# Layer-norm statistics of the residual rows: fused sum on VectorE, centred squares on ScalarE

A Trainium2 kernel in raw Bass, reviewed for correctness before it was run.

## The reference

~~~python
import numpy as np
import jax
import jax.numpy as jnp
def _softmax(x, axis=-1):
    return jax.nn.softmax(x, axis=axis)
def _gelu(x):
    return jax.nn.gelu(x, approximate=True)
def _silu(x):
    return jax.nn.silu(x)
def _sigmoid(x):
    return jax.nn.sigmoid(x)
def _layernorm(x, axis=-1, eps=1e-05):
    m = jnp.mean(x, axis=axis, keepdims=True)
    v = jnp.var(x, axis=axis, keepdims=True)
    return (x - m) / jnp.sqrt(v + eps)
def _scatter_add(tgt, idx, src, axis=0):
    return tgt.at[idx].add(src)
def _segment_sum(src, seg, n):
    return jax.ops.segment_sum(src, seg, n)
kernel_name = 'mk_gnn_resnorm_d1_gnn_r8_53576c'
def setup_inputs(seed: int=0):
    np.random.seed(seed)
    _w = jnp.asarray
    def _rec_inputs():
        import jax
        import jax.numpy as jnp
        _gk = jax.random.key(seed)
        x = -0.0003713 + 1 * jax.random.normal(jax.random.fold_in(_gk, 1), (6250, 128), jnp.float32)
        src = jax.random.randint(jax.random.fold_in(_gk, 2), (200000,), 0, 6250, jnp.int32)
        dst = jnp.minimum((6250 * jax.random.uniform(jax.random.fold_in(_gk, 3), (200000,)) ** 2.0).astype(jnp.int32), 49999)
        _o = jnp.argsort(dst, stable=True)
        src = src[_o]
        dst = dst[_o]
        edge_attr_128 = 2.93046e-05 + 1.00006 * jax.random.normal(jax.random.fold_in(_gk, 12), (200000, 128), jnp.float32)
        return (x, src, dst, edge_attr_128)
    x, src, dst, edge_attr_128 = _rec_inputs()
    def _L0_gnn_setup():
        import jax, jax.numpy as jnp
        import numpy as np
        N = 12500
        E = 80000
        V_IN = 128
        U_IN = 64
        HID = 128
        B = 128
        key = jax.random.key(seed)
        ks = jax.random.split(key, 9)
        x = jax.random.normal(ks[0], (N, V_IN), dtype=jnp.float32)
        edge_index = jax.random.randint(ks[1], (2, E), 0, N, dtype=jnp.int64)
        edge_attr = jax.random.normal(ks[2], (E, HID), dtype=jnp.float32)
        u = jax.random.normal(ks[3], (B, U_IN), dtype=jnp.float32)
        batch = jnp.sort(jax.random.randint(ks[4], (N,), 0, B, dtype=jnp.int64))
        fan_in1 = V_IN + HID + U_IN
        W1 = jax.random.normal(ks[5], (fan_in1, HID), dtype=jnp.float32) / np.sqrt(fan_in1)
        b1 = jnp.zeros((HID,), dtype=jnp.float32)
        W2 = jax.random.normal(ks[6], (HID, HID), dtype=jnp.float32) / np.sqrt(HID)
        b2 = jnp.zeros((HID,), dtype=jnp.float32)
        return {'x': x, 'edge_index': edge_index, 'edge_attr': edge_attr, 'u': u, 'batch': batch, 'W1': W1, 'b1': b1, 'W2': W2, 'b2': b2}
    _L0_gnn_all = _L0_gnn_setup()
    _L0_gnn_in = {k: v for k, v in _L0_gnn_all.items() if k in ('u', 'W1', 'b1', 'W2', 'b2')}
    del _L0_gnn_all
    return {'x': x, 'src': src, 'dst': dst, 'edge_attr_128': edge_attr_128, 'L0_gnn_u': _L0_gnn_in['u'], 'L0_gnn_W1': _L0_gnn_in['W1'], 'L0_gnn_b1': _L0_gnn_in['b1'], 'L0_gnn_W2': _L0_gnn_in['W2'], 'L0_gnn_b2': _L0_gnn_in['b2']}
def reference(x, src, dst, edge_attr_128, L0_gnn_u, L0_gnn_W1, L0_gnn_b1, L0_gnn_W2, L0_gnn_b2):
    import jax
    import jax.numpy as jnp
    def _L0_gnn_ref(x, edge_index, edge_attr, u, batch, W1, b1, W2, b2):
        import jax, jax.numpy as jnp
        import numpy as np
        N = 12500
        E = 80000
        V_IN = 128
        U_IN = 64
        HID = 128
        B = 128
        col = edge_index[1]
        agg = jax.ops.segment_sum(edge_attr, col, num_segments=x.shape[0])
        h = jnp.concatenate([x, agg, u[batch]], axis=1)
        h = jax.nn.relu(h @ W1 + b1)
        return h @ W2 + b2
    edge_index = jnp.stack([src, dst])
    batch0 = jnp.zeros((6250,), jnp.int32)
    x = _layernorm(x + _L0_gnn_ref(x, edge_index, edge_attr_128, L0_gnn_u, batch0, L0_gnn_W1, L0_gnn_b1, L0_gnn_W2, L0_gnn_b2), axis=-1)
    return x
_drawn_inputs = setup_inputs
def setup_inputs(seed=0):
    import zlib
    import numpy as np
    out = dict(_drawn_inputs(seed))
    spreads = {'L0_gnn_b1': (0.0, 0.1), 'L0_gnn_b2': (0.0, 0.1)}
    factors = {}
    for name, (base, spread) in spreads.items():
        noise = np.random.default_rng([zlib.crc32(name.encode()), seed]).standard_normal(out[name].shape)
        drawn = base * np.exp(spread * noise) if base else spread * noise
        out[name] = jnp.asarray(drawn.astype(out[name].dtype))
    for name, factor in factors.items():
        out[name] = (out[name] * factor).astype(out[name].dtype)
    return out
~~~

## The kernel before

This version passed the check below.

~~~python
import concourse.bass as bass
from concourse import mybir
from contextlib import ExitStack
F32 = mybir.dt.float32
I32 = mybir.dt.int32
ALU = mybir.AluOpType
ACT = mybir.ActivationFunctionType
AX = mybir.AxisListType
P = 128
EPS = 1e-5
RUN = 2
WIN = RUN * P
SPAN = 32
TILES = P // SPAN
COLS = 96
GROUPS = 2
WINS = GROUPS * TILES
STEP = WINS * WIN
SLOTS = 8
PAD = 1 << 20
def residual_gnn_layer(nc, x, dst, edge_attr, u, w1, b1, w2, b2, out):
    nodes, feats = x.shape
    edges = edge_attr.shape[0]
    ufeats = u.shape[1]
    full = edges // STEP
    steps = full + 1
    rest = edges - full * STEP
    rest_wins = rest // WIN
    rest_parts = (rest - rest_wins * WIN) // RUN
    assert feats == P and steps <= P and rest and rest % RUN == 0 and PAD > nodes
    rounds = full // SLOTS
    assert full == rounds * SLOTS + 1
    sweeps = -(-nodes // SPAN)
    pair = 2 * P
    blocks = nodes // pair
    last_parts = (nodes - blocks * pair) // 2
    assert nodes == blocks * pair + 2 * last_parts and last_parts
    early = blocks // rounds
    assert early * rounds == blocks and early <= SLOTS // 2
    width = nodes + COLS + SPAN
    edge_full = edge_attr[0:full * STEP, :].rearrange("(s w p r) f -> s p w (r f)", w=WINS, p=P, r=RUN)
    edge_rest = edge_attr[full * STEP:full * STEP + rest_wins * WIN, :].rearrange("(w p r) f -> p w (r f)", p=P, r=RUN)
    edge_last = edge_attr[full * STEP + rest_wins * WIN:edges, :].rearrange("(p r) f -> p (r f)", r=RUN)
    x_full = x[0:blocks * pair, :].rearrange("(b p r) f -> p b (r f)", p=P, r=2)
    x_last = x[blocks * pair:nodes, :].rearrange("(p r) f -> p (r f)", r=2)
    out_full = out[0:blocks * pair, :].rearrange("(b p r) f -> p b (r f)", p=P, r=2)
    out_last = out[blocks * pair:nodes, :].rearrange("(p r) f -> p (r f)", r=2)
    ctx = ExitStack()
    with ctx:
        def sb(name, shape, dt=F32):
            return ctx.enter_context(nc.sbuf_tensor(name, shape, dt))
        def pb(name, shape):
            return ctx.enter_context(nc.psum_tensor(name, shape, F32))
        def sem(name):
            return ctx.enter_context(nc.semaphore(name))
        slots = sb("slots", [P, SLOTS, WINS, RUN * feats])
        tail = sb("tail", [P, WINS, RUN * feats])
        dst_int = sb("dst_int", [steps, WINS, WIN], I32)
        dst_f = sb("dst_f", [steps, WINS, WIN])
        dst_real = sb("dst_real", [steps, WINS, WIN])
        low = sb("low", [steps, WINS])
        high = sb("high", [steps, WINS])
        group_low = sb("group_low", [steps, GROUPS])
        group_high = sb("group_high", [steps, GROUPS])
        bad = sb("bad", [steps, 4, WINS])
        bad_count = sb("bad_count", [steps, 1])
        good = sb("good", [P, 1])
        offset = sb("offset", [steps, WINS])
        row_src = sb("row_src", [steps, GROUPS, TILES, SPAN])
        flag = sb("flag", [1, 1], I32)
        bases = sb("bases", [1, GROUPS, steps], I32)
        edge_node = sb("edge_node", [P, steps, WINS * RUN])
        row_node = sb("row_node", [P, steps, GROUPS])
        iota_int = sb("iota_int", [P, P], I32)
        iota = sb("iota", [P, P])
        iota_span = sb("iota_span", [P, SPAN])
        ident = sb("ident", [P, P])
        ones = sb("ones", [P, P])
        hot = [sb(f"hot{i}", [P, WINS * RUN, SPAN]) for i in range(2)]
        row_hot = [sb(f"row_hot{i}", [P, GROUPS, COLS]) for i in range(2)]
        rows = [sb(f"rows{i}", [P, GROUPS, feats]) for i in range(2)]
        agg_t = sb("agg_t", [P, width])
        x_sb = sb("x_sb", [P, blocks + 1, pair])
        x_t = sb("x_t", [P, blocks + 1, pair])
        w1x = sb("w1x", [P, feats])
        w1a = sb("w1a", [P, feats])
        w1u = sb("w1u", [ufeats, feats])
        w2_sb = sb("w2_sb", [P, feats])
        u_col = sb("u_col", [ufeats, 1])
        b1_col = sb("b1_col", [P, 1])
        bias = sb("bias", [P, 1])
        b2_row = sb("b2_row", [1, feats])
        b2_all = sb("b2_all", [P, feats])
        z = x_sb[:, :, :].rearrange("p b (r f) -> p b r f", r=2)
        hid = [sb(f"hid{i}", [P, pair]) for i in range(2)]
        stats = sb("stats", [P, 2, 2, 6])
        moments = sb("moments", [P, blocks + 1, 2, 2])
        var_eps = sb("var_eps", [P, blocks + 1, 2])
        minus_half = sb("minus_half", [P, 2])
        rstd = sb("rstd", [P, blocks + 1, 2])
        shift = sb("shift", [P, blocks + 1, 2])
        rows_ps = [pb(f"rows_ps{i}", [P, GROUPS, 256]) for i in range(2)]
        cols_ps = [pb(f"cols_ps{i}", [P, GROUPS, 256]) for i in range(2)]
        t_ps = [pb(f"t_ps{i}", [P, 4, P]) for i in range(2)]
        hid_ps = pb("hid_ps", [P, 512])
        y_ps = pb("y_ps", [P, 2, 256])
        edges_in = [sem(f"edges_in{j}") for j in range(SLOTS)]
        tail_zero = sem("tail_zero")
        tail_in = sem("tail_in")
        dst_pad = sem("dst_pad")
        dst_in = sem("dst_in")
        x_in = sem("x_in")
        w_in = sem("w_in")
        iota_made = sem("iota_made")
        ident_made = sem("ident_made")
        ones_made = sem("ones_made")
        agg_zero = sem("agg_zero")
        prep = sem("prep")
        bad_counted = sem("bad_counted")
        bad_summed = sem("bad_summed")
        flag_made = sem("flag_made")
        local_made = sem("local_made")
        row_src_made = sem("row_src_made")
        ids_turned = sem("ids_turned")
        ids_copied = sem("ids_copied")
        bases_turned = sem("bases_turned")
        bases_made = sem("bases_made")
        u_done = sem("u_done")
        bias_made = sem("bias_made")
        b2_spread = sem("b2_spread")
        b2_made = sem("b2_made")
        hot_made = sem("hot_made")
        row_hot_made = sem("row_hot_made")
        level1_done = sem("level1_done")
        rows_copied = sem("rows_copied")
        level2_done = sem("level2_done")
        added0 = sem("added0")
        added1 = sem("added1")
        x_turned = sem("x_turned")
        x_copied = sem("x_copied")
        x_plus_b2 = sem("x_plus_b2")
        hid_done = sem("hid_done")
        hid_made = sem("hid_made")
        y_done = sem("y_done")
        z_made = sem("z_made")
        stats_made = sem("stats_made")
        moments_made = sem("moments_made")
        eps_added = sem("eps_added")
        half_made = sem("half_made")
        rstd_made = sem("rstd_made")
        shift_made = sem("shift_made")
        normed = sem("normed")
        out_stored = sem("out_stored")
        block = ctx.enter_context(nc.Block())
        def block_parts(b):
            return P if b < blocks else last_parts
        def more_sweeps(eng, sweep):
            eng.wait_ge(flag_made, 1)
            enough = eng.value_load(flag[0:1, 0:1], min_val=0, max_val=1)
            with eng.If(enough < 1):
                with eng.Fori(1, sweeps) as k:
                    sweep(k)
        def fills(j):
            return rounds + (1 if j == 0 else 0)
        @block.sync
        def _(sp):
            def load(j, s):
                sp.dma_start(slots[:, j, :, :], edge_full[s]).then_inc(edges_in[j], 16)
            def sweep(k):
                if not isinstance(k, int):
                    sp.wait_ge(level1_done, k * steps)
                for j in range(SLOTS):
                    load(j, j)
                with sp.Fori(0, rounds - 1) as r:
                    for j in range(SLOTS):
                        sp.wait_ge(level1_done, r * SLOTS + (j + 1) + k * steps)
                        load(j, (r + 1) * SLOTS + j)
                sp.wait_ge(level1_done, k * steps + (full - SLOTS))
                load(0, full - 1)
            sp.wait_ge(dst_pad, 1)
            sp.dma_start(dst_int[0:full, :, :], dst[0:full * STEP].rearrange("(s w e) -> s w e", w=WINS, e=WIN)).then_inc(dst_in, 16)
            sp.dma_start(dst_int[full:steps, :, :].rearrange("s w e -> s (w e)")[:, 0:rest],
                         dst[full * STEP:edges].rearrange("(s e) -> s e", s=1)).then_inc(dst_in, 16)
            sweep(0)
            sp.wait_ge(tail_zero, 1)
            if rest_wins:
                sp.dma_start(tail[:, 0:rest_wins, :], edge_rest).then_inc(tail_in, 16)
            if rest_parts:
                sp.dma_start(tail[0:rest_parts, rest_wins, :], edge_last).then_inc(tail_in, 16)
            more_sweeps(sp, sweep)
        tail_loads = 16 * (bool(rest_wins) + bool(rest_parts))
        @block.gpsimd
        def _(pool):
            nc.gpsimd.memset(dst_int[:, :, :], PAD).then_inc(dst_pad, 1)
            nc.gpsimd.iota(iota_int[:, :], [[1, P]], base=0, channel_multiplier=0).then_inc(iota_made, 1)
            nc.gpsimd.memset(ones[:, :], 1.0).then_inc(ones_made, 1)
            pool.wait_ge(ones_made, 1)
            nc.gpsimd.affine_select(out=ident[:, :], in_=ones[:, :], compare_op=ALU.is_equal, fill=0.0,
                                    base=0, pattern=[[-1, P]], channel_multiplier=1).then_inc(ident_made, 1)
            nc.gpsimd.memset(agg_t[:, :], 0.0).then_inc(agg_zero, 1)
            nc.gpsimd.memset(tail[:, :, :], 0.0).then_inc(tail_zero, 1)
            nc.gpsimd.memset(minus_half[:, :], -0.5).then_inc(half_made, 1)
            pool.wait_ge(x_in, 32)
            pool.wait_ge(b2_made, 1)
            def add_b2(b):
                n = P if not isinstance(b, int) else block_parts(b)
                pool.wait_ge(x_turned, b + 1)
                xv = x_sb[0:n, bass.ds(b, 1), :].rearrange("p o (r f) -> p (o r) f", r=2)
                nc.gpsimd.tensor_tensor(xv, xv, b2_all[0:n, :].unsqueeze(1).broadcast_to([n, 2, feats]),
                                        ALU.add).then_inc(x_plus_b2, 1)
            with pool.Fori(0, blocks) as b:
                add_b2(b)
            add_b2(blocks)
            for b in range(1):
                pool.wait_ge(eps_added, 1)
                nc.gpsimd.tensor_tensor(rstd[:, :, :], var_eps[:, :, :],
                                        minus_half[:, 0:1].unsqueeze(1).broadcast_to([P, blocks + 1, 2]),
                                        ALU.pow).then_inc(rstd_made, 1)
        @block.scalar
        def _(act):
            act.dma_start(w1x[:, :], w1[0:feats, :]).then_inc(w_in, 16)
            act.dma_start(w1a[:, :], w1[feats:2 * feats, :]).then_inc(w_in, 16)
            act.dma_start(w1u[:, :], w1[2 * feats:2 * feats + ufeats, :]).then_inc(w_in, 16)
            act.dma_start(w2_sb[:, :], w2).then_inc(w_in, 16)
            act.dma_start(u_col[:, :], u[0:1, :].rearrange("a c -> c a")).then_inc(w_in, 16)
            act.dma_start(b1_col[:, :], b1.rearrange("(c a) -> c a", a=1)).then_inc(w_in, 16)
            act.dma_start(b2_row[:, :], b2.rearrange("(a c) -> a c", a=1)).then_inc(w_in, 16)
            act.dma_start(x_sb[:, 0:blocks, :], x_full).then_inc(x_in, 16)
            act.dma_start(x_sb[0:last_parts, blocks, :], x_last).then_inc(x_in, 16)
            act.wait_ge(u_done, 1)
            nc.scalar.activation(bias[:, :], hid_ps[:, 0:1], ACT.Identity, bias=b1_col[:, :]).then_inc(bias_made, 1)
            act.wait_ge(b2_spread, 1)
            nc.scalar.activation(b2_all[:, :], y_ps[:, 0, 0:feats], ACT.Copy).then_inc(b2_made, 1)
            def copy_rows(i, s, k):
                act.wait_ge(level1_done, k * steps + (s + 1))
                if not (isinstance(s, int) and isinstance(k, int) and s < 2):
                    act.wait_ge(level2_done, k * steps + (s - 1))
                nc.scalar.activation(rows[i][:, :, :], rows_ps[i][:, :, 0:feats], ACT.Copy).then_inc(rows_copied, 1)
            def copy_x(b):
                act.wait_ge(x_turned, b + 1)
                n = P if not isinstance(b, int) else block_parts(b)
                o = x_t[:, bass.ds(b, 1), 0:2 * n].rearrange("f o (p r) -> f (o r) p", r=2)
                nc.scalar.activation(o, hid_ps[:, 0:2 * n].rearrange("f (r p) -> f r p", r=2), ACT.Copy).then_inc(x_copied, 1)
            def sweep(k):
                first = isinstance(k, int)
                for i in range(2):
                    copy_rows(i, i, k)
                    if first and i == 1:
                        pass
                for i in range(2, SLOTS):
                    copy_rows(i % 2, i, k)
                    if first and i % 4 == 1 and (i - 1) // 4 - 1 < 0:
                        pass
                with act.Fori(1, rounds) as r:
                    for j in range(SLOTS):
                        copy_rows(j % 2, r * SLOTS + j, k)
                copy_rows((full - 1) % 2, full - 1, k)
                copy_rows(full % 2, full, k)
            act.wait_ge(bias_made, 1)
            with act.Fori(0, blocks) as b:
                copy_x(b)
            copy_x(blocks)
            sweep(0)
            more_sweeps(act, sweep)
            def relu(b):
                i = 0
                act.wait_ge(hid_done, b + 1)
                n = P if not isinstance(b, int) else block_parts(b)
                act.wait_ge(y_done, b)
                nc.scalar.activation(hid[i][:, 0:2 * n], hid_ps[:, 0:2 * n], ACT.Relu, bias=bias[:, :]).then_inc(hid_made, 1)
            with act.Fori(0, blocks) as b:
                relu(b)
            relu(blocks)
            def normalise(b):
                n = P if not isinstance(b, int) else block_parts(b)
                for r in range(2):
                    last = nc.scalar.activation(z[0:n, bass.ds(b, 1), r, :], z[0:n, bass.ds(b, 1), r, :], ACT.Identity,
                                                scale=rstd[0:n, bass.ds(b, 1), r], bias=shift[0:n, bass.ds(b, 1), r])
                last.then_inc(normed, 1)
            act.wait_ge(rstd_made, 1)
            act.wait_ge(shift_made, 1)
            with act.Fori(0, blocks) as b:
                normalise(b)
                act.wait_ge(normed, b + 1)
                act.dma_start(out_full[:, bass.ds(b, 1), :], z[:, bass.ds(b, 1), :, :].rearrange("p o r f -> p o (r f)")).then_inc(out_stored, 16)
            normalise(blocks)
            act.wait_ge(normed, blocks + 1)
            act.dma_start(out_last, z[0:last_parts, blocks, :, :].rearrange("p r f -> p (r f)")).then_inc(out_stored, 16)
            act.wait_ge(out_stored, 16 * (blocks + 1))
        @block.vector
        def _(dve):
            V = nc.vector
            count = [0]
            def then(ins):
                count[0] += 1
                ins.then_inc(prep, 1)
                dve.wait_ge(prep, count[0])
            dve.wait_ge(iota_made, 1)
            V.tensor_copy(iota[:, :], iota_int[:, :]).then_inc(iota_made, 1)
            V.tensor_copy(iota_span[:, :], iota_int[:, 0:SPAN]).then_inc(iota_made, 1)
            dve.wait_ge(iota_made, 3)
            dve.wait_ge(dst_in, 32)
            then(V.tensor_copy(dst_f[:, :, :], dst_int[:, :, :]))
            V.tensor_reduce(low[:, :], dst_f[:, :, :], AX.X, ALU.min)
            then(V.scalar_tensor_tensor(dst_real[:, :, :], dst_f[:, :, :], float(PAD), dst_f[:, :, :], ALU.is_lt, ALU.mult))
            then(V.tensor_reduce(high[:, :], dst_real[:, :, :], AX.X, ALU.max))
            then(V.tensor_scalar(bad[:, 0, :], low[:, :], 0.0, None, ALU.is_lt))
            then(V.tensor_scalar(low[:, :], low[:, :], float(nodes - 1), None, ALU.min))
            V.tensor_reduce(group_low[:, :], low[:, :].rearrange("s (g t) -> s g t", g=GROUPS), AX.X, ALU.min)
            V.tensor_reduce(group_high[:, :], high[:, :].rearrange("s (g t) -> s g t", g=GROUPS), AX.X, ALU.max)
            V.tensor_scalar(bad[:, 1, :], high[:, :], float(nodes), None, ALU.is_ge)
            then(V.tensor_tensor(bad[:, 2, :], high[:, :], low[:, :], ALU.subtract))
            V.tensor_scalar(bad[:, 2, :], bad[:, 2, :], float(SPAN), None, ALU.is_ge)
            V.memset(bad[:, 3, :], 0.0)
            then(V.tensor_tensor(group_high[:, :], group_high[:, :], group_low[:, :], ALU.subtract))
            then(V.tensor_scalar(bad[:, 3, 0:GROUPS], group_high[:, :], float(COLS), None, ALU.is_ge))
            V.tensor_reduce(bad_count[:, :], bad[:, :, :], AX.XY, ALU.add).then_inc(bad_counted, 1)
            dve.wait_ge(bad_summed, 1)
            then(V.tensor_scalar(good[:, :], t_ps[0][:, 0, 0:1], 0.0, None, ALU.is_equal))
            V.tensor_copy(flag[:, :], good[0:1, :]).then_inc(flag_made, 1)
            V.tensor_scalar(low[:, :], low[:, :], good[0:steps, :], None, ALU.mult)
            then(V.tensor_scalar(group_low[:, :], group_low[:, :], good[0:steps, :], None, ALU.mult))
            V.tensor_tensor(offset[:, :].rearrange("s (g t) -> s g t", g=GROUPS), low[:, :].rearrange("s (g t) -> s g t", g=GROUPS),
                            group_low[:, :].unsqueeze(2).broadcast_to([steps, GROUPS, TILES]), ALU.subtract)
            then(V.tensor_tensor(dst_real[:, :, :], dst_f[:, :, :], low[:, :].unsqueeze(2).broadcast_to([steps, WINS, WIN]), ALU.subtract))
            V.tensor_tensor(row_src[:, :, :, :].rearrange("s g t j -> s (g t) j"),
                            offset[:, :].unsqueeze(2).broadcast_to([steps, WINS, SPAN]),
                            iota[0:steps, 0:SPAN].unsqueeze(1).broadcast_to([steps, WINS, SPAN]), ALU.add).then_inc(local_made, 1)
            for q in range(WINS * RUN // 4):
                dve.wait_ge(ids_turned, q + 1)
                V.tensor_copy(edge_node[:, :, 4 * q:4 * q + 4].rearrange("p s c -> p c s"), t_ps[q % 2][:, :, 0:steps]).then_inc(ids_copied, 1)
            dve.wait_ge(bases_turned, 1)
            V.tensor_copy(row_node[:, :, :].rearrange("p s g -> p g s"), t_ps[0][:, 0:GROUPS, 0:steps])
            V.tensor_copy(bases[:, :, :], t_ps[1][0:1, 0:GROUPS, 0:steps]).then_inc(bases_made, 1)
            dve.wait_ge(bases_made, 1)
            dve.wait_ge(agg_zero, 1)
            def make_hot(i, s, k):
                known = isinstance(s, int) and isinstance(k, int)
                if not (known and s < 2):
                    dve.wait_ge(level1_done, k * steps + (s - 1))
                V.tensor_tensor(hot[i][:, :, :],
                                edge_node[:, bass.ds(s, 1), :].rearrange("p o c -> p (o c)").unsqueeze(2).broadcast_to([P, WINS * RUN, SPAN]),
                                iota_span[:, :].unsqueeze(1).broadcast_to([P, WINS * RUN, SPAN]), ALU.is_equal).then_inc(hot_made, 1)
                if not (known and s < 2):
                    dve.wait_ge(level2_done, k * steps + (s - 1))
                V.tensor_tensor(row_hot[i][:, :, :],
                                row_node[:, bass.ds(s, 1), :].rearrange("p o g -> p (o g)").unsqueeze(2).broadcast_to([P, GROUPS, COLS]),
                                iota[:, 0:COLS].unsqueeze(1).broadcast_to([P, GROUPS, COLS]), ALU.is_equal).then_inc(row_hot_made, 1)
            def add_cols(i, s, k):
                dve.wait_ge(level2_done, k * steps + (s + 1))
                known = isinstance(s, int) and isinstance(k, int)
                for g, (mine, other) in enumerate(((added0, added1), (added1, added0))):
                    if isinstance(k, int):
                        base = dve.value_load(bases[0:1, g, bass.ds(s, 1)], min_val=0, max_val=nodes - 1)
                    else:
                        base = k * SPAN
                    at = agg_t[:, bass.ds(base, COLS)]
                    if not (known and s == 0 and g == 0):
                        dve.wait_ge(other, k * steps + (s + g))
                    V.tensor_tensor(at, at, cols_ps[i][:, g, 0:COLS], ALU.add).then_inc(mine, 1)
            def sweep(k):
                if not isinstance(k, int):
                    dve.wait_ge(hot_made, k * steps)
                    V.tensor_scalar(iota_span[:, :], iota_span[:, :], float(SPAN), None, ALU.add).then_inc(iota_made, 1)
                    dve.wait_ge(iota_made, k + 3)
                make_hot(0, 0, k)
                make_hot(1, 1, k)
                add_cols(0, 0, k)
                for j in range(1, SLOTS):
                    make_hot((j + 1) % 2, j + 1, k)
                    add_cols(j % 2, j, k)
                with dve.Fori(1, rounds) as r:
                    for j in range(SLOTS):
                        make_hot((j + 1) % 2, r * SLOTS + (j + 1), k)
                        add_cols(j % 2, r * SLOTS + j, k)
                make_hot(full % 2, full, k)
                add_cols((full - 1) % 2, full - 1, k)
                add_cols(full % 2, full, k)
            sweep(0)
            more_sweeps(dve, sweep)
            def residual(b):
                n = P if not isinstance(b, int) else block_parts(b)
                dve.wait_ge(y_done, b + 1)
                dve.wait_ge(x_plus_b2, b + 1)
                zb = z[0:n, bass.ds(b, 1), :, :].rearrange("p o r f -> p (o r) f")
                V.tensor_tensor(zb, y_ps[0:n, :, 0:feats], x_sb[0:n, bass.ds(b, 1), :].rearrange("p o (r f) -> p (o r) f", r=2),
                                ALU.add).then_inc(z_made, 1)
                dve.wait_ge(z_made, b + 1)
                for r in range(2):
                    last = V.bn_stats(stats[0:n, 0, r, :], z[0:n, bass.ds(b, 1), r, :].rearrange("p o f -> p (o f)"))
                last.then_inc(stats_made, 1)
                dve.wait_ge(stats_made, b + 1)
                for r in range(2):
                    last = V.bn_aggr(moments[0:n, bass.ds(b, 1), r, :].rearrange("p o f -> p (o f)"), stats[0:n, 0, r, :])
                last.then_inc(moments_made, 1)
                dve.wait_ge(moments_made, b + 1)
            then(V.memset(moments[:, blocks, :, :], 1.0))
            with dve.Fori(0, blocks) as b:
                residual(b)
            residual(blocks)
            V.tensor_scalar(var_eps[:, :, :], moments[:, :, :, 1], EPS, None, ALU.add).then_inc(eps_added, 1)
            dve.wait_ge(rstd_made, 1)
            V.scalar_tensor_tensor(shift[:, :, :], moments[:, :, :, 0], -1.0, rstd[:, :, :], ALU.mult, ALU.mult).then_inc(shift_made, 1)
        @block.tensor
        def _(pe):
            T = nc.tensor
            pe.wait_ge(w_in, 16 * 7)
            T.matmul(hid_ps[:, 0:1], w1u[:, :], u_col[:, :], start=True, stop=True).then_inc(u_done, 1)
            pe.wait_ge(ones_made, 1)
            T.matmul(y_ps[:, 0, 0:feats], ones[0:1, :], b2_row[:, :], start=True, stop=True).then_inc(b2_spread, 1)
            pe.wait_ge(x_in, 32)
            pe.wait_ge(ident_made, 1)
            pe.wait_ge(bias_made, 1)
            def turn_x(b):
                n = P if not isinstance(b, int) else block_parts(b)
                pe.wait_ge(x_copied, b)
                for r in range(2):
                    last = T.transpose(hid_ps[:, r * n:(r + 1) * n], x_sb[0:n, b, r * feats:(r + 1) * feats], ident[0:n, 0:n])
                last.then_inc(x_turned, 1)
            for b in range(blocks + 1):
                turn_x(b)
            pe.wait_ge(bad_counted, 1)
            T.matmul(t_ps[0][:, 0, 0:1], ones[0:steps, :], bad_count[:, :], start=True, stop=True).then_inc(bad_summed, 1)
            pe.wait_ge(local_made, 1)
            for q in range(WINS * RUN // 4):
                if q >= 2:
                    pe.wait_ge(ids_copied, q - 1)
                for c in range(4):
                    w, r = divmod(4 * q + c, RUN)
                    last = T.transpose(t_ps[q % 2][:, c, 0:steps], dst_real[:, w, r:WIN:RUN], ident[0:steps, 0:steps])
                last.then_inc(ids_turned, 1)
            pe.wait_ge(ids_copied, WINS * RUN // 4)
            for g in range(GROUPS):
                T.transpose(t_ps[0][:, g, 0:steps], row_src[:, g, :, :].rearrange("s t j -> s (t j)"), ident[0:steps, 0:steps])
                last = T.transpose(t_ps[1][0:1, g, 0:steps], group_low[:, g:g + 1], ident[0:steps, 0:steps])
            last.then_inc(bases_turned, 1)
            def level1(j, i, s, k, arrived):
                pe.wait_ge(*arrived)
                pe.wait_ge(hot_made, k * steps + (s + 1))
                if not (isinstance(s, int) and isinstance(k, int) and s < 2):
                    pe.wait_ge(rows_copied, k * steps + (s - 1))
                src = tail if j is None else slots[:, j]
                for g in range(GROUPS):
                    for e in range(RUN):
                        for t in range(TILES):
                            w = g * TILES + t
                            last = T.matmul(rows_ps[i][t * SPAN:(t + 1) * SPAN, g, 0:feats], hot[i][:, w * RUN + e, :],
                                            src[:, w, e * feats:(e + 1) * feats], start=(e == 0), stop=(e == RUN - 1),
                                            tile_position=(0, t * SPAN))
                last.then_inc(level1_done, 1)
            def level2(i, s, k):
                pe.wait_ge(rows_copied, k * steps + (s + 1))
                pe.wait_ge(row_hot_made, k * steps + (s + 1))
                if not (isinstance(s, int) and isinstance(k, int) and s < 2):
                    pe.wait_ge(added1, k * steps + (s - 1))
                for g in range(GROUPS):
                    last = T.matmul(cols_ps[i][:, g, 0:COLS], rows[i][:, g, :], row_hot[i][:, g, :], start=True, stop=True)
                last.then_inc(level2_done, 1)
            def sweep(k):
                def arrived(j, r):
                    return edges_in[j], 16 * (k * fills(j) + (r + 1))
                level1(0, 0, 0, k, arrived(0, 0))
                for j in range(1, SLOTS):
                    level1(j, j % 2, j, k, arrived(j, 0))
                    level2((j - 1) % 2, j - 1, k)
                with pe.Fori(1, rounds) as r:
                    for j in range(SLOTS):
                        level1(j, j % 2, r * SLOTS + j, k, arrived(j, r))
                        level2((j - 1) % 2, r * SLOTS + (j - 1), k)
                level1(0, (full - 1) % 2, full - 1, k, arrived(0, rounds))
                level2((full - 2) % 2, full - 2, k)
                level1(None, full % 2, full, k, (tail_in, tail_loads))
                level2((full - 1) % 2, full - 1, k)
                level2(full % 2, full, k)
            pe.wait_ge(x_copied, blocks + 1)
            sweep(0)
            more_sweeps(pe, sweep)
            def products(b):
                n = P if not isinstance(b, int) else block_parts(b)
                pe.wait_ge(hid_made, b)
                T.matmul(hid_ps[:, 0:2 * n], w1x[:, :], x_t[:, bass.ds(b, 1), 0:2 * n].rearrange("f o n -> f (o n)"), start=True, stop=False)
                T.matmul(hid_ps[:, 0:2 * n], w1a[:, :], agg_t[:, bass.ds(b * pair, 2 * n)], start=False, stop=True).then_inc(hid_done, 1)
                pe.wait_ge(hid_made, b + 1)
                pe.wait_ge(z_made, b)
                for r in range(2):
                    last = T.matmul(y_ps[0:n, r, 0:feats], hid[0][:, r:2 * n:2], w2_sb[:, :], start=True, stop=True)
                last.then_inc(y_done, 1)
            pe.wait_ge(added1, steps)
            with pe.Fori(0, blocks) as b:
                products(b)
            products(blocks)
_USED = ["x", "dst", "edge_attr_128", "L0_gnn_u", "L0_gnn_W1", "L0_gnn_b1", "L0_gnn_W2", "L0_gnn_b2"]
def kernel(**inputs):
    import numpy as np
    import concourse.bacc as bacc
    from concourse.bass_utils import run_bass_kernel_spmd
    nc = bacc.Bacc("TRN2", target_bir_lowering=False, num_devices=1)
    arrays, args = {}, []
    for name in _USED:
        a = np.ascontiguousarray(inputs[name])
        arrays[f"in_{name}"] = a
        args.append(nc.dram_tensor(f"in_{name}", a.shape, mybir.dt.from_np(a.dtype), kind="ExternalInput").ap())
    shape = np.asarray(inputs["x"]).shape
    args.append(nc.dram_tensor("out_0", shape, F32, kind="ExternalOutput").ap())
    residual_gnn_layer(nc, *args)
    done = run_bass_kernel_spmd(nc, [arrays], core_ids=[0])
    return done.results[0]["out_0"]
~~~

## The change

The change replaces the `bn_stats`/`bn_aggr` pair. The VectorE add that forms `z` now also sums each row through `accum_out`, and a small `tensor_scalar` turns the sum into a negated mean. ScalarE then squares the centred row with that mean as bias and accumulates the sum of squares, so half of the statistics work leaves VectorE. Variance, `rstd` and `shift` are formed once at the end from the collected columns, and the final normalisation is unchanged.

~~~diff
--- before.py
+++ after.py
@@ -92,10 +92,12 @@
         b2_row = sb("b2_row", [1, feats])
         b2_all = sb("b2_all", [P, feats])
         z = x_sb[:, :, :].rearrange("p b (r f) -> p b r f", r=2)
         hid = [sb(f"hid{i}", [P, pair]) for i in range(2)]
-        stats = sb("stats", [P, 2, 2, 6])
-        moments = sb("moments", [P, blocks + 1, 2, 2])
+        total = sb("total", [P, blocks + 1, 2])
+        neg_mean = sb("neg_mean", [P, blocks + 1, 2])
+        squares = sb("squares", [P, blocks + 1, 2])
+        scratch = sb("scratch", [P, feats])
         var_eps = sb("var_eps", [P, blocks + 1, 2])
         minus_half = sb("minus_half", [P, 2])
         rstd = sb("rstd", [P, blocks + 1, 2])
         shift = sb("shift", [P, blocks + 1, 2])
@@ -142,10 +144,11 @@
         hid_done = sem("hid_done")
         hid_made = sem("hid_made")
         y_done = sem("y_done")
         z_made = sem("z_made")
-        stats_made = sem("stats_made")
-        moments_made = sem("moments_made")
+        stats_clear = sem("stats_clear")
+        mean_made = sem("mean_made")
+        squares_made = sem("squares_made")
         eps_added = sem("eps_added")
         half_made = sem("half_made")
         rstd_made = sem("rstd_made")
         shift_made = sem("shift_made")
@@ -267,11 +270,21 @@
                 act.wait_ge(hid_done, b + 1)
                 n = P if not isinstance(b, int) else block_parts(b)
                 act.wait_ge(y_done, b)
                 nc.scalar.activation(hid[i][:, 0:2 * n], hid_ps[:, 0:2 * n], ACT.Relu, bias=bias[:, :]).then_inc(hid_made, 1)
+            def square(b):
+                n = P if not isinstance(b, int) else block_parts(b)
+                act.wait_ge(mean_made, b + 1)
+                for r in range(2):
+                    last = nc.scalar.activation(scratch[0:n, :], z[0:n, bass.ds(b, 1), r, :].rearrange("p o f -> p (o f)"), ACT.Square,
+                                                bias=neg_mean[0:n, bass.ds(b, 1), r], accum_out=squares[0:n, bass.ds(b, 1), r])
+                last.then_inc(squares_made, 1)
+            act.wait_ge(stats_clear, 1)
             with act.Fori(0, blocks) as b:
                 relu(b)
+                square(b)
             relu(blocks)
+            square(blocks)
             def normalise(b):
                 n = P if not isinstance(b, int) else block_parts(b)
                 for r in range(2):
                     last = nc.scalar.activation(z[0:n, bass.ds(b, 1), r, :], z[0:n, bass.ds(b, 1), r, :], ACT.Identity,
@@ -381,27 +394,26 @@
             def residual(b):
                 n = P if not isinstance(b, int) else block_parts(b)
                 dve.wait_ge(y_done, b + 1)
                 dve.wait_ge(x_plus_b2, b + 1)
-                zb = z[0:n, bass.ds(b, 1), :, :].rearrange("p o r f -> p (o r) f")
-                V.tensor_tensor(zb, y_ps[0:n, :, 0:feats], x_sb[0:n, bass.ds(b, 1), :].rearrange("p o (r f) -> p (o r) f", r=2),
-                                ALU.add).then_inc(z_made, 1)
+                for r in range(2):
+                    last = V.scalar_tensor_tensor(z[0:n, bass.ds(b, 1), r, :].rearrange("p o f -> p (o f)"), y_ps[0:n, r, 0:feats], 1.0,
+                                                  z[0:n, bass.ds(b, 1), r, :].rearrange("p o f -> p (o f)"), ALU.mult, ALU.add,
+                                                  accum_out=total[0:n, bass.ds(b, 1), r])
+                last.then_inc(z_made, 1)
                 dve.wait_ge(z_made, b + 1)
-                for r in range(2):
-                    last = V.bn_stats(stats[0:n, 0, r, :], z[0:n, bass.ds(b, 1), r, :].rearrange("p o f -> p (o f)"))
-                last.then_inc(stats_made, 1)
-                dve.wait_ge(stats_made, b + 1)
-                for r in range(2):
-                    last = V.bn_aggr(moments[0:n, bass.ds(b, 1), r, :].rearrange("p o f -> p (o f)"), stats[0:n, 0, r, :])
-                last.then_inc(moments_made, 1)
-                dve.wait_ge(moments_made, b + 1)
-            then(V.memset(moments[:, blocks, :, :], 1.0))
+                V.tensor_scalar(neg_mean[0:n, bass.ds(b, 1), :], total[0:n, bass.ds(b, 1), :], -1.0 / feats, None, ALU.mult).then_inc(mean_made, 1)
+            V.memset(squares[:, blocks, :], 1.0)
+            then(V.memset(neg_mean[:, blocks, :], 0.0))
+            V.memset(total[:, blocks, :], 0.0).then_inc(stats_clear, 1)
+            dve.wait_ge(stats_clear, 1)
             with dve.Fori(0, blocks) as b:
                 residual(b)
             residual(blocks)
-            V.tensor_scalar(var_eps[:, :, :], moments[:, :, :, 1], EPS, None, ALU.add).then_inc(eps_added, 1)
+            dve.wait_ge(squares_made, blocks + 1)
+            V.tensor_scalar(var_eps[:, :, :], squares[:, :, :], 1.0 / feats, EPS, ALU.mult, ALU.add).then_inc(eps_added, 1)
             dve.wait_ge(rstd_made, 1)
-            V.scalar_tensor_tensor(shift[:, :, :], moments[:, :, :, 0], -1.0, rstd[:, :, :], ALU.mult, ALU.mult).then_inc(shift_made, 1)
+            V.tensor_tensor(shift[:, :, :], neg_mean[:, :, :], rstd[:, :, :], ALU.mult).then_inc(shift_made, 1)
         @block.tensor
         def _(pe):
             T = nc.tensor
             pe.wait_ge(w_in, 16 * 7)
~~~

## The check

The check is the build for the chip, then a run in the instruction-level simulator with its race detector on. The run must end, and the outputs must be finite and agree with the reference within bounds. The ways it can end:

A. it passes
B. a data race: two accesses to the same memory (SBUF, PSUM or DRAM) that nothing orders, a PSUM bank conflict among them
C. a semaphore race: a wait that different increments can meet, or an increment or clear that is not ordered with a wait and can change what the wait sees
D. deadlock or hang: instructions wait on each other for ever, whether the build finds the cycle, the simulator stops, or the run times out
E. NaN or inf turns up in an output or on the way
F. wrong values: finite, but they differ from the reference by more than the check allows
G. a read of memory that was never written or still holds another tile's data, or an access out of bounds
H. the build refuses the kernel: no space, an operand or instruction that the hardware rules do not allow, or a check of the builder such as low-precision accumulation
I. the chip stops the program with an error

## The review, before the run

Sizes: `nodes` = 6250, `blocks` = 24, `last_parts` = 53, `full` = 97, `steps` = 98. The residual loop makes 24 trips plus a tail, so its semaphores end at 25.

**Order and deadlock.** ScalarE now runs `relu(b)`, `square(b)`, `relu(b+1)`.
- `square(b)` waits `mean_made >= b+1`. That needs `y_done >= b+1` and `x_plus_b2 >= b+1`.
- `y_done` needs `hid_made >= b+1`, which `relu(b)` has already raised, and `z_made >= b`. Nothing there depends on `square(b)` or later ScalarE work, so there is no cycle.
- VectorE waits on ScalarE only after its loop, at `squares_made, blocks + 1`; 25 increments arrive.
- `stats_clear` is raised once, after `more_sweeps`, and VectorE needs nothing from ScalarE between its sweep and that point.

**`z` and `y_ps`.** Two `scalar_tensor_tensor` calls replace one add.
- `z_made` sits on the second, and VectorE completes in order; the old `bn_stats` pair relied on the same rule.
- TensorE rewrites `y_ps` only after `pe.wait_ge(z_made, b)`, so both reads have finished.
- `z` aliases `x_sb`. The Pool add of `b2` is ordered by `x_plus_b2`.
- `square` reads `z` after `mean_made`, which follows VectorE's own `z_made` wait.
- `normalise` overwrites `z` only after `rstd_made`, which follows all 25 squares through `eps_added`.

**`total`, `neg_mean`, `squares`.**
- The read of `total` follows `dve.wait_ge(z_made, b + 1)`.
- `neg_mean` is read by `shift` on VectorE with no direct self-wait. The order still holds: `mean_made` 25, `square(24)`, `squares_made` 25, then VectorE.
- Each trip uses separate columns, so VectorE writing `neg_mean` for b+1 does not touch what ScalarE reads for b.

**Uninitialised reads.** `var_eps` and `shift` read all 128 partitions of column 24, while the tail writes only 53. The memsets fill `squares` with 1 and `neg_mean` with 0 first, so Pool's `pow` sees positive numbers everywhere. The tail's accumulators overwrite those fills only after the `stats_clear` waits on both engines. `accum_out` must store the sum rather than add to old bytes, which is its usual meaning.

**`minus_half`.** Pool never waits on `half_made`. The chain `x_plus_b2`, VectorE, ScalarE, `eps_added` still orders the memset before the `pow`.

**`scratch`.** This place deserves the least trust. Both `r` calls write the same `scratch[0:n, :]` with no wait between them, on every trip. Nobody reads it, so this is purely write after write on one in-order engine. The hazard the Trainium skill measures under "VectorE: DVE Perf Modes" is a same-engine read after write, and none occurs here. TensorE's accumulating matmuls already write one region back to back in the version that passed. A detector that also demanded a wait between such ScalarE writes would report this spot.

**Operands.** `y_ps` is the only PSUM tensor input, all data are fp32, and all operands start at partition 0. The `[n, 1]` slices with `bass.ds(b, 1)` have the form already used for `scale` and `bias` in `normalise`. An `accum_out` at a register-held offset is new here, a small build risk. SBUF grows by about 616 bytes per partition to roughly 201,000, under the usable space of about 208 KiB. The semaphore count rises by one, to about 55.

**Numerics.** The accumulator is the row sum. `neg_mean` = -sum/128. `Square` with that bias gives (z - mean)², and `squares`/128 + 1e-5 is the reference's biased variance plus eps. `shift` = -mean·rstd matches `normalise`. Centring before squaring avoids cancellation.

Chances: A 74%, B 13%, C 1%, D 2%, E 2%, F 2%, G 1%, H 4%, I 1%.

Forecast: A

## The result

The version failed with a data race.

~~~text
RaceCondition: Single-core race (core 0)
WRITE(scratch) without proper synchronization with prior op WRITE(scratch) which is Activation instruction #136, but this WRITE is only synchronized with Activation instructions through #135.
Prior Instruction I-624 : ACT Activation out=[dt.float32@scratch_set:[[128, 128], [1, 128]], dt.float32@squares_set:R[Activation_tmp_622][[50, 128], [2, 1]]] in=[dt.float32@x_sb_set:R[Activation_tmp_614][[6400, 128], [1, 128]], dt.float32@neg_mean_set:R[Activation_tmp_620][[50, 128], [2, 1]], 1, 0] func=ActivationFunctionType.Square 
Current Instruction I-639 : ACT Activation out=[dt.float32@scratch_set:[[128, 128], [1, 128]], dt.float32@squares_set:R[Activation_tmp_637][[50, 128], [2, 1]]] in=[dt.float32@x_sb_set:R[Activation_tmp_629][[6400, 128], [1, 128]], dt.float32@neg_mean_set:R[Activation_tmp_635][[50, 128], [2, 1]], 1, 0] func=ActivationFunctionType.Square  update:S[squares_made]++1
~~~

## The repair

A later version passed the same check. Against the failing version:

~~~diff
--- before.py
+++ after.py
@@ -96,7 +96,7 @@
         total = sb("total", [P, blocks + 1, 2])
         neg_mean = sb("neg_mean", [P, blocks + 1, 2])
         squares = sb("squares", [P, blocks + 1, 2])
-        scratch = sb("scratch", [P, feats])
+        scratch = sb("scratch", [P, 2, feats])
         var_eps = sb("var_eps", [P, blocks + 1, 2])
         minus_half = sb("minus_half", [P, 2])
         rstd = sb("rstd", [P, blocks + 1, 2])
@@ -274,8 +274,9 @@
             def square(b):
                 n = P if not isinstance(b, int) else block_parts(b)
                 act.wait_ge(mean_made, b + 1)
+                act.wait_ge(squares_made, b)
                 for r in range(2):
-                    last = nc.scalar.activation(scratch[0:n, :], z[0:n, bass.ds(b, 1), r, :].rearrange("p o f -> p (o f)"), ACT.Square,
+                    last = nc.scalar.activation(scratch[0:n, r, :], z[0:n, bass.ds(b, 1), r, :].rearrange("p o f -> p (o f)"), ACT.Square,
                                                 bias=neg_mean[0:n, bass.ds(b, 1), r], accum_out=squares[0:n, bass.ds(b, 1), r])
                 last.then_inc(squares_made, 1)
             act.wait_ge(stats_clear, 1)
~~~

## Which parts matter

Each of these was run through the same check:

- only the part of the repair at lines 99 to 99 (from `scratch = sb("scratch", [P, feats])`) of the failing version: was refused by the build ("AssertionError: activation free size mismatch: AP[0] has 256 elements per partition, AP[1] has 128 elements per partition /   line 517, in kernel: residual_gnn_layer(nc, *args) /   line 222, in residual_gnn_layer: @block.scalar")
- only the part of the repair at lines 277 to 278 (from `for r in range(2):`) of the failing version: was refused by the build ("IndexError: too many indices for AP: access pattern is 2-dimensional, but 3 were indexed /   line 518, in kernel: residual_gnn_layer(nc, *args) /   line 222, in residual_gnn_layer: @block.scalar")

## Why

**The fault.** `square(b)` issues two ScalarE activations per trip, and both write the same bytes:

- `for r in range(2):`
- `last = nc.scalar.activation(scratch[0:n, :], ...`

The buffer is declared once as `scratch = sb("scratch", [P, feats])`. Its slice does not contain `r`, while `z`, `neg_mean`'s bias column and `squares` are all indexed by `r`. The elementwise result of `Square` is unwanted, but `accum_out` does not remove the ordinary output, so each call is a full write of 128 columns.

**How the message comes about.** The increment sits after the loop, in `last.then_inc(squares_made, 1)`, so only the `r = 1` call carries it. In the report, I-639 has `update:S[squares_made]++1` and I-624 has no update. The pair is therefore `r = 0` followed by `r = 1`. Both outputs cover 128 partitions, so this is a trip of the main loop and not the 53-partition tail.

The only wait before the two calls is `act.wait_ge(mean_made, b + 1)`. Going backwards, that value comes from VectorE after `y_done`, which follows `hid_made`, which `relu(b)` raised. So the wait proves that ScalarE has finished everything up to `relu(b)`, the instruction directly before the first square. This matches "only synchronized with Activation instructions through #135" against prior instruction #136. Nothing signals or awaits the completion of the `r = 0` square before the `r = 1` square writes. Program order on ScalarE alone did not satisfy the checker here.

**The repair.** Widening to `[P, 2, feats]` and writing `scratch[0:n, r, :]` gives each call its own half. The two writes of one trip no longer overlap, so the reported pair is gone. This removes the overlap itself and does not merely hide it.

These two lines need each other:
- The wider buffer without the index is refused with "AP[0] has 256 elements per partition".
- The index, run together with the added wait but without the wider buffer, is refused with "too many indices for AP".

Neither of those runs says anything about the race.

**The added wait.** `act.wait_ge(squares_made, b)` orders each trip's squares after the previous trip's. If finishing one ScalarE instruction implies that the earlier ones have finished, this already held. `square(b+1)` waits for `mean_made >= b + 2`, which depends on `relu(b+1)`, and `relu(b+1)` stands after `square(b)` in the ScalarE stream. The word "through" in the message suggests that the checker credits all earlier instructions along with the one awaited. On that reading the wait is redundant, and it could not separate the two calls inside one trip in any case. Widening and indexing without the wait was not run, so the evidence does not settle whether the wait is needed.

The rest of the change (`total`, `neg_mean`, `squares`, the memsets and the final variance) is the same in the version that passed.

## On a chip

No wrong result is to be expected on a chip from these two writes, because no instruction reads `scratch` and either order of the two writes leaves `z`, `squares` and the output the same. This rests on the code; no chip run is shown, so on this evidence only the checker objects.

## The review in hindsight

The review named the right place, `scratch`, and described the fault exactly: "Both `r` calls write the same `scratch[0:n, :]` with no wait between them, on every trip." It still chose A and left B at 13%.

The step that went wrong was judging by harm. It argued that the measured hazard "is a same-engine read after write, and none occurs here." But the check lists any two accesses to the same memory that nothing orders, and two writes qualify whether or not anyone reads the bytes.

The second support was "TensorE's accumulating matmuls already write one region back to back in the version that passed." That precedent was assumed to carry over to ScalarE. The passing kernel offers none there: `hid` is rewritten only after `act.wait_ge(y_done, b)`, `rows[i]` only after a `level2_done` wait, and `x_t` and `z` are written in disjoint columns. On VectorE, the old `stats[0:n, 0, r, :]` gave each `r` its own slot, and the second write to `bad[:, 3, 0:GROUPS]` came only after a `then(...)` wait. In each of those places, successive writes on one engine had been given a wait or their own space.

## What to carry to other kernels

When an instruction is used only for its accumulated output, treat its discarded elementwise output as a real write and check it like any other buffer. In a short unrolled loop on an engine other than TensorE, see whether every destination carries the loop index; if one does not, the passes need separate slices, or a wait or an explicit drain between them that shows the earlier pass complete. Where an enclosing loop comes back to the same slices, check that its trips are ordered too. Neither engine order nor the absence of a reader satisfied this race checker for two ScalarE writes, and back-to-back accumulating matmuls that pass are no precedent for them.
